# A change to a kernel

A Trainium2 kernel in raw Bass. Each change is traced through the code before it is run; then its result is given, and at the end why.

## The inputs

From the reference program:

~~~python
kernel_name = 'mk_prb_d1_jaxref_r8_3e673c'
~~~

The reference program's inputs, by name, type and shape:

~~~text
L0_attn_x: float32 [8, 512, 128]
L0_attn_ln_g: float32 [128]
L0_attn_ln_b: float32 [128]
L0_attn_combine_w: float32 [128, 256]
L0_attn_combine_b: float32 [128]
L0_attn_f_in_w: float32 [512, 128]
L0_attn_f_conv_w: float32 [256, 4]
L0_attn_f_conv_b: float32 [256]
L0_attn_f_x_w: float32 [40, 256]
L0_attn_f_dt_w: float32 [256, 8]
L0_attn_f_dt_b: float32 [256]
L0_attn_f_A_log: float32 [256, 16]
L0_attn_f_D: float32 [256]
L0_attn_f_out_w: float32 [128, 256]
L0_attn_b_in_w: float32 [512, 128]
L0_attn_b_conv_w: float32 [256, 4]
L0_attn_b_conv_b: float32 [256]
L0_attn_b_x_w: float32 [40, 256]
L0_attn_b_dt_w: float32 [256, 8]
L0_attn_b_dt_b: float32 [256]
L0_attn_b_A_log: float32 [256, 16]
L0_attn_b_D: float32 [256]
L0_attn_b_out_w: float32 [128, 256]
L0_ffn_router_w: float32 [8, 128]
L0_ffn_gate_w: float32 [8, 352, 128]
L0_ffn_up_w: float32 [8, 352, 128]
L0_ffn_down_w: float32 [8, 128, 352]
~~~

## The kernel

This version passes the check below. Parts that the changes do not touch are left out, as marked.

~~~python
import concourse.bass as bass
from concourse import mybir
from contextlib import ExitStack
F32 = mybir.dt.float32
I32 = mybir.dt.int32
U32 = mybir.dt.uint32
ALU = mybir.AluOpType
ACT = mybir.ActivationFunctionType
AX_X = mybir.AxisListType.X
P = 128
NB, L, H = 8, 512, 128
KB = L // P
NBLK = NB * KB
DI, DS, DR, NTAP = 256, 16, 8, 4
NDBC = DR + 2 * DS
G, DD = 4, 32
R = DS // G
J = DI // DD
RH = 2
NSTEP = J * R // RH
UNITS = 2 * NB
E, IF, IFP = 8, 352, 384
NCH = IFP // P
NTILE = NBLK + E - 1
EPS = 1e-5
LAST = UNITS * NSTEP
NP, NR = 3, 5
NA, NH = 6, 13
LEAD = 2
LATE = 2
CLEAR = 3
WARM, WARM_PAUSE = 16, 4
GATHER_ORDER = (0, 1, 2, 3, 6, 4, 5, 7)
NW, ND = 2, 2
SILU_SET, EXP_SET = "silu_and_others", "natural_log_exp_and_others"
GATE_ON_DVE = (3, 4, 5, 2 * UNITS - 1)
C_ON_DVE = (41, 56, 180, 217, 226, LAST - 1)
C_ID, C_TRI, C_SEL, C_IOTA, C_THR, C_NOTFIRST, C_TILE = 0, 128, 256, 288, 296, 328, 584
C_SPREAD = C_TILE + NTILE
C_FOUR = C_SPREAD + 4 * P
C_END = C_FOUR + P
NCOL = 14
def front_step(v, even, odd):
    return NSTEP * v + (odd if v % 2 and v > 1 else even)
def fronts(m, even, odd):
    return [v for v in range(1, UNITS) if front_step(v, even, odd) == m]
def turns(m, k):
    return [b for b in range(1, NB) if NSTEP * 2 * b + k == m]
def ln_step(c, part):
    return (0, 3, 6, 9, 13, 15, 18, 21)[c] + (-3, 0, 2, 3, 3, 4, 5)[part]
def norms(m, part):
    return [c for c in range(NB) if ln_step(c, part) == m]
R0 = ln_step(NB - 1, 6) + 1
F0 = R0 + 29
G0 = F0 + 7 * NTILE // 2 + 14
def tiles_at(m, k, more=0):
    return [n for n in range(NTILE + more) if F0 + 7 * n // 2 + k == m]
def gates_at(m, k):
    return [n for n in tiles_at(m, k) if n % 2 or n == NTILE - 1]
def gather_step(b):
    return G0 + 4 * GATHER_ORDER.index(b)
def gathers(m, k):
    return [b for b in range(NB) if gather_step(b) + k == m]
def out_step(b, k):
    s0 = NSTEP * (2 * b + 1)
    if b < NB - 1:
        return s0 + NSTEP + (11, 11, 12, 12, 10, 13, 13, 12)[k]
    return s0 + (8, 9, 18, 21, 4, 22, 25, 17)[k]
FOUR = gather_step(GATHER_ORDER[-1]) + 10
STEPS = max(LAST + 6, out_step(NB - 1, 6) + 1, gather_step(NB - 1) + 10)
def place(s):
    return s // 4, s % 2, (s // 2) % 2
def c_on_pool(m):
    return m + 1 - sum(x <= m for x in C_ON_DVE)
def gates_on_dve(i):
    return sum(x <= i for x in GATE_ON_DVE)
def gates_on_pool(i):
    return i + 1 - gates_on_dve(i)
def c_on_dve(m):
    return sum(x <= m for x in C_ON_DVE)
def mamba_moe_kernel(nc, x, in_wT, conv_wT, x_wT, dt_wT, A_log, out_w, comb_wT, comb_b,
                     col_vectors, router_wT, gate_up, down, consts, out):
    ctx = ExitStack()
    with ctx:
        def sb(name, shape, dt=F32):
            return ctx.enter_context(nc.sbuf_tensor(name, shape, dt))
        def sem(name):
            return ctx.enter_context(nc.semaphore(name))
        def sems(name, n):
            return [sem(f"{name}{i}") for i in range(n)]
        def dram(name, shape, dt=F32):
            return nc.dram_tensor(name, shape, dt, kind="Internal").ap()
        xn_d = dram("xn_scratch", (NBLK * P, H))
        attn_d = dram("attn_scratch", (NBLK * P, H))
        sorted_d = dram("sorted_tokens", (NTILE * P, H))
        ffn_d = dram("sorted_ffn", (NTILE * P, H))
        dbc_d = dram("dbc_scratch", (2, NDBC, L))
        def by_batch(t, b):
            return t.rearrange("(b k p) h -> b p k h", b=NB, p=P)[b]
        cst = sb("cst", [P, C_END])
        ones = sb("ones", [P, P])
        w_in = sb("w_in", [P, 2, NTAP + 1, DI])
        w_x = sb("w_x", [P, 2, 2, NDBC])
        w_dt = sb("w_dt", [DR, 2, DI])
        diag_D = sb("diag_D", [P, 4, P])
        w_out = sb("w_out", [P, 2, 2, H])
        cols = sb("cols", [P, 16])
        A_sb = sb("A_sb", [P, 2, J, R])
        rw = sb("rw", [P, E])
        comb_bias = sb("comb_bias", [1, H])
        xn = sb("xn", [P, 2, KB, H])
        xn2 = sb("xn2", [P, KB, H])
        stats = sb("stats", [P, (NB - 1) * KB, 6])
        moments = sb("moments", [P, NB, KB, 2])
        rstd = sb("rstd", [P, NB, 2, KB])
        shift = sb("shift", [P, NB, 2, KB])
        xnT = sb("xnT", [P, L])
        xpad = sb("xpad", [P, L + 6])
        xi = sb("xi", [P, 2, 2, L])
        tmpA = sb("tmpA", [P, 2, L])
        tmpB = sb("tmpB", [P, 2, L])
        du = sb("du", [P, 3, L])
        zs = sb("zs", [P, 2, 2, L])
        dbc = tmpB[0:NDBC, 1, :]
        delta_rep = sb("delta_rep", [P, NR, L])
        B_rep = sb("B_rep", [P, 2, R, L])
        C_rep = sb("C_rep", [P, 2, R, L])
        dA = sb("dA", [P, NA, RH * L + 1])
        hs = sb("hs", [P, NH, RH * L])
        yg = sb("yg", [P, 2, 2, L])
        x_in = sb("x_in", [P, KB, H])
        root1 = sb("root1", [P, NB, KB])
        gu_w = sb("gu_w", [P, NW, 2, IFP])
        dn_w = sb("dn_w", [P, ND, NCH, H])
        xs = sb("xs", [P, 2, H])
        xsT = sb("xsT", [P, 2, P])
        th_f = sb("th_f", [P, 3, IFP])
        up_f = sb("up_f", [P, 2, IFP])
        ys = sb("ys", [P, 2, H])
        attn_in = sb("attn_in", [P, 2, KB, H])
        xin = attn_in
        late_in = (xn[:, 0, :, :], attn_in[:, 0, :, :])
        last = th_f[:, :, :].rearrange("p a c -> p (a c)")
        z_four, yg_four, w_four = last[:, 0:L], last[:, L:2 * L], last[:, 2 * L:2 * L + H]
        logits = sb("logits", [P, NBLK, E])
        pos_u = sb("pos_u", [P, NBLK], U32)
        ej_i = sb("ej_i", [P, NTILE], I32)
        small = sb("small", [P, 64])
        def bank(name):
            return ctx.enter_context(nc.psum_tensor(name, [P, 512], F32))
        Y, F, M = bank("y"), bank("front"), bank("moe")
        in_b = ctx.enter_context(nc.psum_tensor("in_b", [P, R + 1, L], F32))
        ident = cst[:, C_ID:C_ID + P]
        tri = cst[:, C_TRI:C_TRI + P]
        sel = cst[:, C_SEL:C_SEL + DD]
        four = cst[:, C_FOUR:C_FOUR + P]
        def spread(j):
            return cst[:, C_SPREAD + j % 4 * P:C_SPREAD + (j % 4 + 1) * P]
        cwb = C_rep[:, 1, :, :].rearrange("p b c -> p (b c)").rearrange("p (d k c) -> p d k c", d=2, k=NTAP)
        inw_t = B_rep[:, 1, :, :].rearrange("p b c -> p (b c)")[:, 0:2 * 2 * DI].rearrange("p (d c) -> p d c", d=2)
        outw_t = hs[:, 0, 0:2 * DI].rearrange("p (d c) -> p d c", d=2)
        combw_t = hs[:, 1, 0:2 * H].rearrange("p (d o) -> p d o", d=2)
        x_rest = hs[:, 2:6, :].rearrange("p a c -> p (a c)")[:, 0:(NB - 1) * KB * H].rearrange(
            "p (n h) -> p n h", h=H)
        def conv_bias(d, h):
            return cols[:, 2 * d + h:2 * d + h + 1]
        def dt_bias(d, h):
            return cols[:, 4 + 2 * d + h:5 + 2 * d + h]
        def rows_of(b):
            return gu_w[:, b % 2, :, :].rearrange("p a c -> p (a c)")[:, 0:KB * H].rearrange("p (k h) -> p k h", h=H)
        def scratch(i, n=NBLK * E):
            return gu_w[:, i // 3, :, :].rearrange("p a b -> p (a b)")[:, (i % 3) * 256:(i % 3) * 256 + n]
        in_front, in_back, in_w, in_out, in_all_x = sem("in_front"), sem("in_back"), sem("in_w"), sem("in_out"), sem("in_all_x")
        in_x = sems("in_x", 2)
        out_xn = sems("out_xn", 2)
        in_again = sem("in_again")
        out_dbc = sem("out_dbc")
        in_half, in_bc = sems("in_half", 2), sems("in_bc", 2)
        in_pair = sems("in_pair", NP)
        in_base, out_attn = sem("in_base"), sem("out_attn")
        out_clear = sem("out_clear")
        in_sort, out_sort = sems("in_sort", 2), sems("out_sort", 2)
        in_xs = sems("in_xs", 2)
        in_expert, in_down = sems("in_expert", NW), sems("in_down", ND)
        out_ys = sems("out_ys", 2)
        in_gather = sems("in_gather", 2)
        in_attn, out_fin = sems("in_attn", 2), sems("out_fin", 2)
        in_late = sems("in_late", LATE)
        pe_wout, pe_xn_turned, pe_logits, pe_x_turned = sem("pe_wout"), sem("pe_xn_turned"), sem("pe_logits"), sem("pe_x_turned")
        pe_in, pe_z, pe_dbc, pe_dt = sem("pe_in"), sem("pe_z"), sem("pe_dbc"), sem("pe_dt")
        pe_skip, pe_first, pe_du, pe_y, pe_out = sem("pe_skip"), sem("pe_first"), sem("pe_du"), sem("pe_y"), sem("pe_out")
        pe_base, pe_late, pe_fin = sem("pe_base"), sem("pe_late"), sem("pe_fin")
        pe_route, pe_xs, pe_gate, pe_up, pe_down = sem("pe_route"), sem("pe_xs"), sem("pe_gate"), sem("pe_up"), sem("pe_down")
        act_xnT, act_logits, act_xpad = sem("act_xnT"), sem("act_logits"), sem("act_xpad")
        act_rstd, act_xn, act_xn2 = sem("act_rstd"), sem("act_xn"), sem("act_xn2")
        act_xin, act_xi, act_z, act_zs = sem("act_xin"), sem("act_xi"), sem("act_z"), sem("act_zs")
        act_dbc, act_dt, act_abs = sem("act_dbc"), sem("act_dt"), sem("act_abs")
        act_root1, act_base = sem("act_root1"), sem("act_base")
        act_exp, act_log, act_A, act_decay = sem("act_exp"), sem("act_log"), sem("act_A"), sem("act_decay")
        act_first, act_gate, act_thf = sem("act_first"), sem("act_gate"), sem("act_thf")
        act_xsT, act_ys = sem("act_xsT"), sem("act_ys")
        act_route, act_fin = sem("act_route"), sem("act_fin")
        act_y, act_up, act_out = sem("act_y"), sem("act_up"), sem("act_out")
        dve_const, dve_win, dve_diag, dve_wout = sem("dve_const"), sem("dve_win"), sem("dve_diag"), sem("dve_wout")
        dve_norm, dve_shift, dve_xn2 = sem("dve_norm"), sem("dve_shift"), sem("dve_xn2")
        dve_delta, dve_du = sem("dve_delta"), sem("dve_du")
        dve_mult, dve_scan, dve_C, dve_gated = sem("dve_mult"), sem("dve_scan"), sem("dve_C"), sem("dve_gated")
        dve_route = sem("dve_route")
        pool_zero = sem("pool_zero")
        pool_win, pool_delta, pool_du, pool_C = sem("pool_win"), sem("pool_delta"), sem("pool_du"), sem("pool_C")
        pool_gated, pool_acted = sem("pool_gated"), sem("pool_acted")
        in_four, pe_four, act_four, pe_last_y = sem("in_four"), sem("pe_four"), sem("act_four"), sem("pe_last_y")
        dve_last_gate, pe_last_out = sem("dve_last_gate"), sem("pe_last_out")
        N_ONE, N_POS, N_TILE_EXPERT = 5, 19, 21
        def wait_delta(e, v, h):
            if v == 0 and h == 0:
                e.wait_ge(dve_delta, 1)
            else:
                e.wait_ge(pool_delta, 2 * v + h)
        def wait_du(e, v, h):
            if v == 0 and h == 0:
                e.wait_ge(dve_du, 1)
            else:
                e.wait_ge(pool_du, 2 * v + h)
        def wait_gated(e, i):
            if i in GATE_ON_DVE:
                e.wait_ge(dve_gated, gates_on_dve(i))
            else:
                e.wait_ge(pool_gated, gates_on_pool(i))
        def wait_bc(e, v):
            if v == 0:
                for h in range(2):
                    e.wait_ge(in_half[h], 16)
            e.wait_ge(in_bc[v % 2], 32 * (v // 2 + 1) - (16 if v % 2 == 0 else 0))
        def du_slot(v, h):
            return 1 + v % 2 if h else 0
        def wait_c(e, m):
            e.wait_ge(pool_C, c_on_pool(m))
            if c_on_dve(m):
                e.wait_ge(dve_C, c_on_dve(m))
        def wait_pair(e, q):
            if q == 0:
                e.wait_ge(act_first, 2)
            else:
                e.wait_ge(in_pair[q % NP], 32 * ((q - 1) // NP + 1 if q % NP else q // NP))
        def sync_program(e):
            e.dma_start(xin[:, 0, :, :], by_batch(x, 0)).then_inc(in_x[0], 16)
            n = NTAP * DI
            flat_cwb = cwb.rearrange("p d k c -> p (d k c)")
            e.dma_start(ident, consts[:, C_ID:C_ID + P]).then_inc(in_front, 16)
            e.dma_start(inw_t[:, 0, :], in_wT[:, 0, :]).then_inc(in_front, 16)
            e.dma_start(flat_cwb[:, 0:n], conv_wT[0:n].unsqueeze(0).broadcast_to([P, n])).then_inc(in_front, 16)
            e.dma_start(cols[:, 0:NCOL], col_vectors).then_inc(in_front, 16)
            e.dma_start(w_x[:, :, :, :], x_wT).then_inc(in_w, 16)
            e.dma_start(w_dt[:, :, :], dt_wT).then_inc(in_w, 16)
            e.dma_start(A_sb[:, :, :, :], A_log).then_inc(in_w, 16)
            e.dma_start(x_rest, x[KB * P:, :].rearrange("(n p) h -> p n h", p=P)).then_inc(in_all_x, 16)
            e.dma_start(cst[:, P:C_FOUR], consts[:, P:C_FOUR]).then_inc(in_back, 16)
            e.dma_start(outw_t, out_w).then_inc(in_out, 16)
            e.dma_start(combw_t, comb_wT).then_inc(in_out, 16)
            e.dma_start(rw[:, :], router_wT).then_inc(in_out, 16)
            e.dma_start(comb_bias[:, :], comb_b).then_inc(in_out, 16)
            e.dma_start(inw_t[:, 1, :], in_wT[:, 1, :]).then_inc(in_back, 16)
            e.dma_start(flat_cwb[:, n:], conv_wT[n:].unsqueeze(0).broadcast_to([P, n])).then_inc(in_back, 16)
            def store_norm(c):
                e.wait_ge(act_xn, c + 1)
                e.dma_start(by_batch(xn_d, c), xn[:, c % 2, :, :]).then_inc(out_xn[c % 2], 16)
            def load_again(b):
                e.wait_ge(pe_x_turned, b)
                e.dma_start(xn2[:, :, :], by_batch(x, b)).then_inc(in_again, 16)
            def store_dbc(v):
                e.wait_ge(act_dbc, v + 1)
                if v >= 2:
                    wait_bc(e, v - 2)
                e.dma_start(dbc_d[v % 2], dbc).then_inc(out_dbc, 16)
# ... lines 276 to 293 left out
            def load_pair(v, p):
                q = 4 * v + p
                wait_delta(e, v, p // 2)
                for j in range(2):
                    if 2 * q + j >= NR:
                        e.wait_ge(act_decay, 2 * (2 * q + j - NR) + 2)
                    c = (2 * p + j) % 4 * DD
                    e.dma_start(delta_rep[:, (2 * q + j) % NR, :], tmpA[c:c + DD, p // 2, :]
                                .unsqueeze(1).broadcast_to([DD, G, L])).then_inc(in_pair[q % NP], 16)
# ... lines 303 to 307 left out
            def clear_sorted(n):
                w = min(KB, NTILE - n)
                if n == 0:
                    e.wait_ge(pool_zero, 1)
                e.dma_start(flat[:, n:n + w, :],
                            up_f[:, :, :].rearrange("p a c -> p (a c)")[:, 0:w * H].rearrange(
                                "p (n h) -> p n h", h=H)).then_inc(out_clear, 16)
            for m in range(STEPS):
# ... lines 316 to 339 left out
                for c in norms(m, 2):
                    store_norm(c)
                if m == FOUR - 8:
                    e.dma_start(four, consts[:, C_FOUR:]).then_inc(in_four, 16)
                for b in range(NB):
# ... lines 345 to 398 left out
        def tensor_program(e):
            def turn_xn(c):
                e.wait_ge(act_xn, c + 1)
                if c == 0:
                    e.wait_ge(act_z, 2)
                else:
                    e.wait_ge(act_logits, c)
                for k in range(KB):
                    i = e.transpose(M[:, k * P:(k + 1) * P], xn[:, c % 2, k, :], ident)
                i.then_inc(pe_xn_turned, 1)
            def router(c):
                e.wait_ge(act_xnT, c + 1)
                for k in range(KB):
                    i = e.matmul(M[:, k * E:(k + 1) * E], xnT[:, k * P:(k + 1) * P], rw[:, :], start=True, stop=True)
                i.then_inc(pe_logits, 1)
            def turn_x(b):
                e.wait_ge(act_xn2, b + 1)
                if b == 0:
                    e.wait_ge(dve_xn2, 1)
                    e.wait_ge(in_front, 64)
                else:
                    e.wait_ge(act_z, 2 * (2 * b - 1) + 2)
                    if b >= 2:
                        e.wait_ge(act_out, b - 1)
                for k in range(KB):
                    i = e.transpose(F[:, k * P:(k + 1) * P], xn2[:, k, :], ident)
                i.then_inc(pe_x_turned, 1)
# ... lines 426 to 447 left out
            def z_proj(v, h):
                b, d = divmod(v, 2)
                if v == 0:
                    e.wait_ge(dve_win, 3)
                    e.wait_ge(act_first, h + 1)
                elif h:
                    e.wait_ge(act_z, 2 * v + 1)
                else:
                    e.wait_ge(act_dt, 2 * v + 2)
                e.matmul((M if v == 0 and h else F)[:, :], w_in[:, d, NTAP, h * P:(h + 1) * P], xpad[:, 3:3 + L],
                         start=True, stop=True).then_inc(pe_z, 1)
            def x_proj(v):
                d = v % 2
                if v == 0:
                    e.wait_ge(in_w, 48)
                for h in range(2):
                    e.wait_ge(act_xi, 2 * v + h + 1)
                    i = e.matmul(F[0:NDBC, :], w_x[:, d, h, :], xi[:, v % 2, h, :], start=(h == 0), stop=(h == 1))
                i.then_inc(pe_dbc, 1)
            def dt_proj(v, h):
                d = v % 2
                if h and v:
                    e.wait_ge(act_dt, 2 * v + 1)
                else:
                    e.wait_ge(act_dbc, v + 1)
                e.matmul((M if v == 0 and h else F)[:, :], w_dt[:, d, h * P:(h + 1) * P], dbc[0:DR, :], start=True, stop=True).then_inc(pe_dt, 1)
            def spread_du(v, j):
                wait_du(e, v, j // 4)
                if J * v + j >= 2:
                    e.wait_ge(dve_scan, 2 * (J * v + j - 1))
                e.matmul(in_b[:, 2 + 2 * (j % 2), :], spread(j), du[:, du_slot(v, j // 4), :],
                         start=True, stop=True).then_inc(pe_du, 1)
            def first_pair(j):
                e.wait_ge(in_back, 48)
                wait_delta(e, 0, 0)
                e.wait_ge(act_dt, j + 1)
                e.matmul((F, M)[j][:, :], spread(j), tmpA[:, 0, :], start=True, stop=True).then_inc(pe_first, 1)
            def first_skip():
                e.wait_ge(dve_diag, 1)
                e.wait_ge(dve_wout, 1)
                e.matmul(Y[:, :], diag_D[:, 0, :], xi[:, 0, 0, :], start=True, stop=False,
                         skip_group_check=True).then_inc(pe_skip, 1)
            def skip(i):
                u, h = divmod(i, 2)
                if i - 1 in GATE_ON_DVE:
                    wait_gated(e, i - 1)
                else:
                    e.wait_ge(act_y, gates_on_pool(i - 1))
                e.wait_ge(act_xi, i + 1)
                e.wait_ge(dve_diag, 4)
                e.matmul(Y[:, :], diag_D[:, 2 * (u % 2) + h, :], xi[:, u % 2, h, :], start=True, stop=False,
                         skip_group_check=True).then_inc(pe_skip, 1)
            def sum_states(u, h, rh, groups=(0, 1, 2, 3), signal=True):
                m = NSTEP * u + 8 * h
                wait_c(e, m + 2 * groups[-1] + rh)
                for r in range(RH):
                    for c in groups:
                        i = e.matmul(Y[c * DD:(c + 1) * DD, :], sel, hs[:, (m + 2 * c + rh) % NH, r * L:(r + 1) * L],
                                     start=False, stop=(rh == 1 and r == RH - 1), skip_group_check=True)
                if signal:
                    i.then_inc(pe_y, 1)
            def four_w():
                e.wait_ge(act_fin, NB - LATE)
                e.wait_ge(in_four, 16)
                e.matmul(M[:, 0:H], four, w_out[:, 1, 1, :], start=True, stop=True).then_inc(pe_four, 1)
            def four_z():
                e.wait_ge(act_four, 1)
                e.wait_ge(act_zs, 2 * UNITS)
                e.matmul(M[:, :], four, zs[:, (UNITS - 1) % 2, 1, :], start=True, stop=True).then_inc(pe_four, 1)
            def last_sums():
                e.wait_ge(dve_scan, LAST - 2)
                for r in range(R):
                    n = LAST - 2 + r // RH
                    if r % RH == 0:
                        wait_c(e, n)
                    i = e.matmul(in_b[r * DD:(r + 1) * DD, 2, :], sel, hs[:, n % NH, r % RH * L:(r % RH + 1) * L],
                                 start=True, stop=True, skip_group_check=True)
                i.then_inc(pe_last_y, 1)
            def last_out():
                for k in range(KB):
                    if k % 2 == 0:
                        e.wait_ge(dve_last_gate, k // 2 + 1)
                    i = e.matmul(F[:, k * H:(k + 1) * H], yg_four[:, k * P:(k + 1) * P], w_four,
                                 start=False, stop=True, skip_group_check=True)
                i.then_inc(pe_last_out, 1)
            def bias_mm(b):
                if b < NB - 1:
                    e.wait_ge(act_z, 2 * (2 * b + 3) + 2)
                else:
                    e.wait_ge(act_out, NB - 1)
                if b == 0:
                    e.wait_ge(dve_const, 1)
                e.matmul(F[:, :].rearrange("p (k h) -> p k h", k=KB), ones[0:1, :],
                         comb_bias[:, :].unsqueeze(1).broadcast_to([1, KB, H]),
                         start=True, stop=False, skip_group_check=True)
            def residual_mm(b):
                e.wait_ge(act_base, b + 1)
                e.matmul(F[:, :], ident, x_in[:, :, :].rearrange("p k h -> p (k h)"),
                         start=False, stop=False, skip_group_check=True).then_inc(pe_base, 1)
            def experts_mm(b):
                e.wait_ge(in_late[b - (NB - LATE)], 64)
                e.matmul(F[:, :], ident, late_in[b - (NB - LATE)].rearrange("p k h -> p (k h)"),
                         start=False, stop=False, skip_group_check=True).then_inc(pe_late, 1)
            def final_mm(b):
                if b:
                    e.wait_ge(act_fin, b)
                else:
                    e.wait_ge(act_ys, NTILE)
                    e.wait_ge(act_up, NTILE)
                e.wait_ge(in_attn[b % 2], 16 * (b // 2 + 1))
                e.matmul(M[:, :], ident, attn_in[:, b % 2, :, :].rearrange("p k h -> p (k h)"), start=True, stop=False)
                e.wait_ge(in_gather[b % 2], 64 * (b // 2 + 1))
                e.matmul(M[:, :], ident, rows_of(b).rearrange("p k h -> p (k h)"),
                         start=False, stop=True).then_inc(pe_fin, 1)
            def out_mm(b, q):
                wait_gated(e, 4 * b + q)
                for k in range(KB):
                    i = e.matmul(F[:, k * H:(k + 1) * H], yg[:, q // 2, q % 2, k * P:(k + 1) * P],
                                 w_out[:, q // 2, q % 2, :], start=False, stop=(q == 3 and b < NB - 1),
                                 skip_group_check=True)
                i.then_inc(pe_out, 1)
# ... lines 569 to 592 left out
            for m in range(STEPS):
# ... lines 594 to 610 left out
                for v in fronts(m, -13, -13):
                    if v > 1:
                        in_proj(v, 1, 1)
                if m >= 12 and m - 12 < LAST - 8 and (m - 12) % 8 == 0:
                    u2, s2 = divmod(m - 12, NSTEP)
                    sum_states(u2, s2 // 8, 0)
                for v in fronts(m, -10, -11):
                    x_proj(v)
                for b in turns(m, -18):
                    turn_x(b)
                if m % 2 and m > 1 and m + 1 < LAST:
                    v, k = divmod(m + 1, NSTEP)
                    spread_du(v, k // 2)
# ... lines 624 to 663 left out
                for b in gathers(m, 7):
                    if b < NB - LATE:
                        final_mm(b)
                if m >= 13 and m - 13 < LAST - 8 and (m - 13) % 8 == 0:
                    u2, s2 = divmod(m - 13, NSTEP)
                    sum_states(u2, s2 // 8, 1)
# ... lines 670 to 690 left out
                if m == R0 + 3:
                    e.wait_ge(dve_route, N_ONE)
                    e.matmul(M[:, 0:256], tri, scratch(0), start=True, stop=True)
                    e.matmul(M[:, 256:512], ones[:, :], scratch(0), start=True, stop=True).then_inc(pe_route, 1)
                if m == F0 + 5:
                    e.wait_ge(dve_route, N_TILE_EXPERT)
                    e.wait_ge(in_xs[0], 16)
                    e.transpose(M[:, IFP:IFP + P], xs[:, 0, :], ident).then_inc(pe_xs, 1)
                for rh in range(RH):
                    if m == LAST + rh:
                        sum_states(UNITS - 1, 1, rh, (0, 1, 2))
                if m == FOUR:
                    four_w()
                if m == FOUR + 2:
                    four_z()
                if m == LAST + 4:
                    last_sums()
                if m == LAST + 6:
                    last_out()
        def scalar_program(e):
            def inverse_root(first, n):
                e.wait_ge(dve_norm, 4 * min(first, 1) + 4)
                r = rstd[:, first:first + n, :, :].rearrange("p c i k -> p (c i k)")
                e.activation(r, r, ACT.Ln).then_inc(act_rstd, 1)
                e.wait_ge(act_rstd, 2 * min(first, 1) + 1)
                e.activation(r, r, ACT.Exp, scale=-0.5).then_inc(act_rstd, 1)
            def normalize(dst, src, c, i, done, n=KB):
                for k in range(n):
                    o = e.activation(dst[:, k, :], src[:, k, :], ACT.Identity, scale=rstd[:, c, i, k:k + 1],
                                     bias=shift[:, c, i, k:k + 1])
                o.then_inc(done, 1)
            def norm_one(c):
                e.wait_ge(dve_shift, min(c, 1) + 1)
                e.wait_ge(in_x[c % 2], 16 * (c // 2 + 1))
                if c >= 2:
                    e.wait_ge(out_xn[c % 2], 16 * (c // 2))
                    e.wait_ge(pe_xn_turned, c - 1)
                normalize(xn[:, c % 2, :, :], xin[:, c % 2, :, :], c, 0, act_xn)
            def residual(b):
                if b == 0:
                    e.wait_ge(act_rstd, 4)
                    e.wait_ge(dve_shift, 2)
                    e.activation(root1[:, :, :], rstd[:, :, 0, :], ACT.Identity, bias=1.0).then_inc(act_root1, 1)
                    e.wait_ge(act_root1, 1)
                e.wait_ge(in_base, 16 * (b + 1))
                for k in range(KB):
                    o = e.activation(x_in[:, k, :], x_in[:, k, :], ACT.Identity, scale=root1[:, b, k:k + 1],
                                     bias=shift[:, b, 0, k:k + 1])
                o.then_inc(act_base, 1)
            def norm_two(b):
                e.wait_ge(dve_shift, min(b, 1) + 1)
                if b == 0:
                    e.wait_ge(in_x[0], 16)
                else:
                    e.wait_ge(in_again, 16 * b)
                normalize(xn2, xn2 if b else xin[:, 0, :, :], b, 1, act_xn2, KB if b else 2)
            def turned_xn(c):
                e.wait_ge(pe_xn_turned, c + 1)
                e.copy(xnT[:, :], M[:, :]).then_inc(act_xnT, 1)
            def keep_logits(c):
                e.wait_ge(pe_logits, c + 1)
                e.copy(logits[:, c * KB:(c + 1) * KB, :].rearrange("p k e -> p (k e)"),
                       M[:, 0:KB * E]).then_inc(act_logits, 1)
            def turned_x(b):
                e.wait_ge(pe_x_turned, b + 1)
                if b == 0:
                    e.wait_ge(dve_const, 3)
                    e.wait_ge(in_front, 64)
                if b:
                    e.wait_ge(pe_z, 2 * (2 * b - 1) + 2)
                e.activation(xpad[:, 3:3 + L], F[:, :], ACT.Identity,
                             scale=cols[:, 12:13], bias=cols[:, 13:14]).then_inc(act_xpad, 1)
            def first_xi(h):
                e.wait_ge(pe_in, h + 1)
                e.activation(xi[:, 0, h, :], (F, M)[h][:, :], ACT.Silu, bias=conv_bias(0, h)).then_inc(act_xi, 1)
            def keep_xi(v, h):
                e.wait_ge(pe_in, 2 * v + h + 1)
                if v >= 2:
                    e.wait_ge(pe_skip, 2 * (v - 2) + 2)
                    wait_du(e, v - 2, 1)
                e.activation(xi[:, v % 2, h, :], F[:, :], ACT.Identity, bias=conv_bias(v % 2, h)).then_inc(act_xin, 1)
            def keep_z(v, h):
                e.wait_ge(pe_z, 2 * v + h + 1)
                if v >= 2:
                    wait_gated(e, 2 * (v - 2) + h)
                e.copy(zs[:, v % 2, h, :], (M if v == 0 and h else F)[:, :]).then_inc(act_z, 1)
            def silu(v):
                if v < UNITS:
                    e.wait_ge(act_xin, 2 * v)
                    t = xi[:, v % 2, :, :]
                    e.activation(t, t, ACT.Silu).then_inc(act_xi, 2)
                e.wait_ge(act_z, 2 * (v - 1) + 2)
                t = zs[:, (v - 1) % 2, :, :]
                e.activation(t, t, ACT.Silu).then_inc(act_zs, 2)
            def dbc_out(v):
                e.wait_ge(pe_dbc, v + 1)
                if v >= 1:
                    wait_delta(e, v - 1, 1)
                e.copy(dbc, F[0:NDBC, :]).then_inc(act_dbc, 1)
# ... lines 790 to 802 left out
            def softplus(v, h):
                e.wait_ge(act_dt, 2 * v + h + 1)
                if v and h == 0:
                    e.activation(tmpA[:, h, :], tmpB[:, h, :], ACT.Relu)
                    e.activation(tmpB[:, h, :], tmpB[:, h, :], ACT.Abs).then_inc(act_abs, 1)
                    e.wait_ge(act_abs, v)
                e.activation(tmpB[:, h, :], tmpB[:, h, :], ACT.Exp, scale=-1.0).then_inc(act_exp, 1)
                e.wait_ge(act_exp, 2 * v + h + 1)
                e.activation(tmpB[:, h, :], tmpB[:, h, :], ACT.Ln, bias=1.0).then_inc(act_log, 1)
            def next_y(i):
                u, h = divmod(i, 2)
                e.wait_ge(pe_y, 2 * i + 2)
                if u >= 2:
                    e.wait_ge(pe_out, i - 3)
                e.copy(yg[:, u % 2, h, :], Y[:, :]).then_inc(act_y, 1)
# ... lines 818 to 836 left out
            def table(name):
                if held[-1:] != [name]:
                    e.preload_act_table_set(name)
                    held.append(name)
# ... lines 841 to 866 left out
            for m in range(STEPS):
# ... lines 868 to 926 left out
                for v in range(1, UNITS + 1):
                    if front_step(v, -12, -12) == m:
                        table(SILU_SET)
                        silu(v)
                if m + LEAD < LAST:
                    table(EXP_SET)
                    decay(m + LEAD)
# ... lines 934 to 948 left out
                for b in range(NB):
                    if out_step(b, 5) == m:
# ... lines 951 to 958 left out
                        e.copy(xnT[:, :], F[:, :]).then_inc(act_out, 1)
                if m == F0 + 6:
                    e.wait_ge(pe_xs, 1)
                    e.copy(xsT[:, 0, :], M[:, IFP:IFP + P]).then_inc(act_xsT, 1)
                if m == FOUR + 1:
                    e.wait_ge(pe_four, 1)
                    e.copy(w_four, M[:, 0:H]).then_inc(act_four, 1)
                if m == FOUR + 3:
                    e.wait_ge(pe_four, 2)
                    e.copy(z_four, M[:, :]).then_inc(act_four, 1)
# ... lines 969 to 973 left out
        def vector_program(e):
# ... lines 975 to 988 left out
            def shifts(first, n):
                e.wait_ge(act_rstd, 2 * min(first, 1) + 2)
                for i in range(2):
                    o = e.scalar_tensor_tensor(shift[:, first:first + n, i, :], rstd[:, first:first + n, i, :], -1.0,
                                               moments[:, first:first + n, :, 0], ALU.mult, ALU.mult)
                o.then_inc(dve_shift, 1)
# ... lines 995 to 1030 left out
            def times_C(m):
                u, s = divmod(m, NSTEP)
                p, rh, jj = place(s)
                e.wait_ge(dve_scan, m + 1)
                e.tensor_tensor(hs[:, m % NH, :], hs[:, m % NH, :],
                                C_rep[:, u % 2, RH * rh:RH * rh + RH, :].rearrange("p r t -> p (r t)"),
                                ALU.mult).then_inc(dve_C, 1)
            def gate(i):
                u, h = divmod(i, 2)
                e.wait_ge(pe_y, 2 * i + 2)
                e.wait_ge(act_zs, i + 1)
                if u >= 2:
                    e.wait_ge(pe_out, 4 * (u // 2) if i == 2 * UNITS - 1 else i - 3)
                e.tensor_tensor(yg[:, u % 2, h, :], Y[:, :], zs[:, u % 2, h, :], ALU.mult).then_inc(dve_gated, 1)
            def last_gate():
                e.wait_ge(pe_last_y, 1)
                e.wait_ge(act_four, 2)
                for k in range(2):
                    n = slice(k * L // 2, (k + 1) * L // 2)
                    e.tensor_tensor(yg_four[:, n], in_b[:, 2, n], z_four[:, n], ALU.mult).then_inc(dve_last_gate, 1)
# ... lines 1051 to 1153 left out
            for m in range(STEPS):
                u, s = divmod(m, NSTEP)
                for i in GATE_ON_DVE:
                    if m == (LAST + 5 if i == 2 * UNITS - 1 else 8 * i + 15):
                        gate(i)
                if m == LAST + 5:
                    last_gate()
                for i in range(2):
                    if m >= R0:
                        route(2 * (m - R0) + i)
                    if m < LAST and m % 2 == 0:
                        du_B(m + i)
                    elif m < LAST:
                        scan(m - 1 + i)
                for x in C_ON_DVE:
                    if m % 2 and x in (m - 1, m):
                        times_C(x)
        def gpsimd_program(e):
            e.memset(up_f[:, :, :], 0.0).then_inc(pool_zero, 1)
            def delta_du(v, h):
                e.wait_ge(act_log, 2 * v + h + 1)
                e.tensor_tensor(tmpA[:, h, :], tmpA[:, h, :], tmpB[:, h, :], ALU.add).then_inc(pool_delta, 1)
                wait_delta(e, v, h)
                e.wait_ge(act_xi, 2 * v + h + 1)
                if v >= 1 + h:
                    e.wait_ge(pe_du, J * (v - 1 - h) + 4 + 4 * h)
                e.tensor_tensor(du[:, du_slot(v, h), :], tmpA[:, h, :], xi[:, v % 2, h, :],
                                ALU.mult).then_inc(pool_du, 1)
# ... lines 1182 to 1186 left out
            for m in range(STEPS):
# ... lines 1188 to 1224 left out
                for h in range(2):
                    for v in fronts(m, (-7, -4)[h], (-8, -6)[h]):
                        delta_du(v, h)
                if m < LAST and m not in C_ON_DVE:
                    p, rh, jj = place(s)
                    e.wait_ge(dve_scan, m + 1)
# ... lines 1231 to 1253 left out
def shape_constants():
# ... lines 1255 to 1261 left out
    c[:, C_NOTFIRST:C_NOTFIRST + E * NBLK] = np.tile(np.arange(NBLK) > 0, E)
    c[:, C_TILE:C_TILE + NTILE] = np.arange(NTILE)
    c[:, C_SPREAD:C_SPREAD + 4 * P] = np.repeat(np.eye(P), G, axis=1)
    c[P - DD:, C_FOUR:C_FOUR + P] = np.tile(np.eye(DD), (1, R))
    return c
def kernel(**inputs):
# ... lines 1268 to 1271 left out
    def both(name, lay):
        return np.ascontiguousarray(np.stack([lay(a[f"L0_attn_{d}_{name}"]) for d in "fb"]))
    def halves(v):
        return v.reshape(2, P).T
# ... lines 1276 to 1302 left out
    for name, v in arrays.items():
        v = np.ascontiguousarray(v)
        fed["in_" + name] = v
        args.append(nc.dram_tensor("in_" + name, v.shape, mybir.dt.from_np(v.dtype), kind="ExternalInput").ap())
    out = nc.dram_tensor("out_0", (NBLK * P, H), F32, kind="ExternalOutput").ap()
# ... lines 1308 to 1311 left out
~~~

## The check

Each version is built for the chip and then run in the instruction-level simulator with its race detector on. The run must end, and the outputs must be finite and agree with the reference within bounds. A version can fail by a data race, a semaphore race, a deadlock, NaN or inf, wrong values, a read of memory that it has not written, or a refusal by the build. The simulator fills memory that was never written with NaN and refuses most reads of bytes that still belong to an earlier tile.

## Change 1, to the kernel above

~~~diff
--- before.py
+++ after.py
@@ -34,7 +34,7 @@
 NW, ND = 2, 2
 SILU_SET, EXP_SET = "silu_and_others", "natural_log_exp_and_others"
 GATE_ON_DVE = (3, 4, 5, 2 * UNITS - 1)
-C_ON_DVE = (41, 56, 180, 217, 226, LAST - 1)
+C_ON_DVE = (41, 56, 217, 226, LAST - 1)
 C_ID, C_TRI, C_SEL, C_IOTA, C_THR, C_NOTFIRST, C_TILE = 0, 128, 256, 288, 296, 328, 584
 C_SPREAD = C_TILE + NTILE
 C_FOUR = C_SPREAD + 4 * P
@@ -52,13 +52,13 @@
     return [c for c in range(NB) if ln_step(c, part) == m]
 R0 = ln_step(NB - 1, 6) + 1
 F0 = R0 + 29
-G0 = F0 + 7 * NTILE // 2 + 14
+G0 = F0 + 13 * NTILE // 4 + 15
 def tiles_at(m, k, more=0):
-    return [n for n in range(NTILE + more) if F0 + 7 * n // 2 + k == m]
+    return [n for n in range(NTILE + more) if F0 + 13 * n // 4 + k == m]
 def gates_at(m, k):
     return [n for n in tiles_at(m, k) if n % 2 or n == NTILE - 1]
 def gather_step(b):
-    return G0 + 4 * GATHER_ORDER.index(b)
+    return G0 + 9 * GATHER_ORDER.index(b) // 2
 def gathers(m, k):
     return [b for b in range(NB) if gather_step(b) + k == m]
 def out_step(b, k):
~~~

### Trace

1. The diff, in order.
 - `C_ON_DVE` loses step 180. This moves one C multiply of `hs` from VectorE to GpSimd and changes the `dve_C` and `pool_C` counts.
 - `G0` changes its formula, so the gathers, finals and `FOUR` move.
 - `tiles_at` goes from 7n/2 to 13n/4, so the expert tiles (`xs`, `gu_w`, `dn_w`, `th_f`, bank M) are spaced more closely.
 - `gather_step` spaces gathers by 9/2 instead of 4.

2. Constants. J = 256/32 = 8, R = 16/4 = 4, NSTEP = 8*4/2 = 16, UNITS = 16, LAST = 256. NBLK = 32, NTILE = 39. R0 = 21 + 5 + 1 = 27 and F0 = 56.

3. `C_ON_DVE`. Could a count and its producer disagree? `c_on_pool(180)` was 181 - 3 = 178 and is now 181 - 2 = 179. `c_on_dve(180)` falls from 3 to 2. GpSimd takes step 180 through `m not in C_ON_DVE`. VectorE takes its steps through `for x in C_ON_DVE`, and `wait_c` uses the same two helpers. For step 41 the values are pool 41 and DVE 1, as before. For 255 they are pool 251 and DVE 5, which matches five entries. The printed users all derive from the one tuple, so this closes for them.

4. Tile steps. n = 0, 1, 2, 3, 4 now start at 56, 59, 62, 65, 69. n = 19 starts at 56 + 61 = 117. n = 38 starts at 56 + 123 = 179, where it was 189. Gaps are 3, 3, 3, 4. The tile bodies are mostly in left-out lines, so their relative order across engines cannot be fully checked. The first tile's printed steps, F0+5 and F0+6, are unchanged.

5. Gathers. G0 was 56 + 136 + 14 = 206. It is now 56 + 507//4 + 15 = 56 + 126 + 15 = 197. With order (0,1,2,3,6,4,5,7) the steps are 197, 201, 206, 210, 215, 219, 224, 228. The last was 234. The final matmuls at +7 for b < 6 end with b = 5 at 231.

6. `FOUR = gather_step(GATHER_ORDER[-1]) + 10` was 244 and is now 238. `STEPS` remains the max of 262, `out_step(7, 6) + 1` = 240 + 25 + 1 = 266, and 238, so 266 steps still run.

7. `four_w` at m = 238 waits `act_fin` >= 6 and `in_four` >= 16. The load of `four` is at `FOUR - 8` = 230, and the sixth final matmul is issued at 231, before 238 on TensorE. The ScalarE line that raises `act_fin` is left out. No printed obstacle here.

8. `four_z` is issued on TensorE at `FOUR + 2` = 240. Its waits are `e.wait_ge(act_four, 1)` and `e.wait_ge(act_zs, 2 * UNITS)`, that is 32. Which step of ScalarE brings `act_zs` to 32? `silu(v)` ends with `.then_inc(act_zs, 2)`, and the loop runs v from 1 to 16 at `front_step(v, -12, -12)`. v = 1 is at 4, v = 8 at 116, and v = 16 at 256 - 12 = 244. Sixteen calls give 32, so the last call, at ScalarE step 244, is needed. The gates' `act_zs` wait of i + 1, with i up to 31, agrees with this total.

9. What does ScalarE do before its step 244? At `m == FOUR + 3` it runs `e.wait_ge(pe_four, 2)` and then the copy to `z_four`. FOUR + 3 was 247, after 244. It is now 241, before 244. ScalarE issues its stream in order, so step 244 is not reached while this wait stands.

10. Where does `pe_four` become 2? `four_w` gives the first increment and `four_z` the second. `four_z` waits for `act_zs` = 32. At ScalarE step 241 only v = 1..15 have run; v = 15 is at 240 - 12 = 228, so the count is 30. TensorE holds at 240 for 32, and ScalarE holds at 241 for `pe_four` = 2. Each needs the other's later instruction, whatever the timing.

11. Could another increment break the cycle? The printed `act_zs` increment is only in `silu`, and a further one would let `gate(31)` read an unfinished z. `four_z` also reads `zs[:, 1, 1, :]`, which is exactly what `silu(16)` produces. The cycle stands.

12. Rest. The denser tiles might have hazards in unseen lines, but none follows from what is printed. The C move closes in step 3. The cycle of steps 8 to 10 is certain on every schedule: TensorE stops at 240, ScalarE at 241, and the other engines then starve. The forecast is a deadlock.

Verdict before the run: it deadlocks (chance of passing: 3 in 100).

### Result

The version deadlocked.

~~~text
DeadlockException: Deadlock detected!
simulate(): machine quiescent with 14 timeline(s) still parked — deadlock:
  Core 0: PE waits for ACT, ACT waits for PE.
  Core 0: PE is stuck at I-4533 (Matmult, kernel.py:516): act_zs (Sem171) is 30 and must be >= 32. ACT I-7018 (Activation, kernel.py:784) would add 2, but comes 12 instructions after I-7003, where ACT is stuck.
  Core 0: ACT is stuck at I-7003 (TensorCopy, kernel.py:968): pe_four (Sem213) is 1 and must be >= 2. PE I-4533 (Matmult, kernel.py:516) would add 1, but PE is stuck at it.
  Core 0: SP is stuck at I-1985 (DMACopy, kernel.py:301): act_decay (Sem180) is 244 and must be >= 246. ACT I-7007 (Activation, kernel.py:833) would add 1, but comes 3 instructions after I-7003, where ACT is stuck; 11 more instructions would add to it.
  Core 0: PL is stuck at I-10121 (TensorTensor, kernel.py:1233): dve_scan (Sem201) is 
~~~

## Trying a fix

Steps 8 to 10 found it: PE's `act_zs` 30 of 32 is `four_z` at 240, ACT's `pe_four` 1 of 2 the copy at 241. The `G0` and `gather_step` lines pulled `FOUR` below `silu(16)`'s step 244, so `FOUR` needs that floor.

~~~diff
--- before.py
+++ after.py
@@ -67,5 +67,5 @@
         return s0 + NSTEP + (11, 11, 12, 12, 10, 13, 13, 12)[k]
     return s0 + (8, 9, 18, 21, 4, 22, 25, 17)[k]
-FOUR = gather_step(GATHER_ORDER[-1]) + 10
+FOUR = max(gather_step(GATHER_ORDER[-1]) + 10, front_step(UNITS, -12, -12))
 STEPS = max(LAST + 6, out_step(NB - 1, 6) + 1, gather_step(NB - 1) + 10)
 def place(s):
~~~

`front_step(16, -12, -12)` is 244, so `FOUR` is 244 again: ScalarE runs `silu(16)` at 244 before its copies at 245 and 247, and TensorE waits at 246. The tile, gather and C changes stay. The failing run had already passed `four_w`, so all tiles and six finals were through. What remains is a fault in the last steps or the left-out gather lines that the deadlock hid; it seems unlikely. Chance of passing: 88 in 100.

The patched version passed the check.

The pass bears out the cause, with the denser tiles, `gather_step` and the moved C multiply kept; the patched version was not run on a chip. It cures the cycle. "The `G0` and `gather_step` lines pulled `FOUR`" is half false: `G0` takes off 9, `gather_step` adds 3. Given up is the earlier `FOUR`; on printed lines 241 already breaks this cycle, since `silu` precedes the copy within step 244.

## Why change 1 failed

The rule: a wait on an in-order engine must not stand ahead of the instruction that its partner needs to satisfy it. It comes from the code's waits and from the Trainium skill's PSUM page, which has ScalarE's queue as strict FIFO and matmuls in program order. Before the change, 234 + 10 = 244 protected these lines. No schedule escapes this cycle, so a chip would hang too (not run).

The trace in hindsight. The trace's forecast was right, and steps 8 to 10 decided it. The message prints the counts and the instruction order; the step numbers come from the code. Recounted and confirmed: gathers at 197 to 228, `STEPS` 266, pool count 179 at step 180. Steps 4, 7 and 12 left doubts on left-out lines (tile bodies, the `act_fin` increment). The first result settles step 7, since `four_w` had run. The patched version keeps the denser tiles and the moved C multiply and passes, which settles those for the simulator only.

To carry over. When a schedule constant is derived from another one that a change moves, recompute it and check that every wait placed by it still comes after, on the same in-order engine, the instruction that its partner engine needs.
